# Merging the one-hot transpose and the slot-weight product of the expert gather into one float32r matmul per node tile

A Trainium2 kernel in raw Bass, reviewed for correctness before it was run.

## The reference

~~~python
import numpy as np
import jax
import jax.numpy as jnp
def _softmax(x, axis=-1):
    return jax.nn.softmax(x, axis=axis)
def _gelu(x):
    return jax.nn.gelu(x, approximate=True)
def _silu(x):
    return jax.nn.silu(x)
def _sigmoid(x):
    return jax.nn.sigmoid(x)
def _layernorm(x, axis=-1, eps=1e-05):
    m = jnp.mean(x, axis=axis, keepdims=True)
    v = jnp.var(x, axis=axis, keepdims=True)
    return (x - m) / jnp.sqrt(v + eps)
def _scatter_add(tgt, idx, src, axis=0):
    return tgt.at[idx].add(src)
def _segment_sum(src, seg, n):
    return jax.ops.segment_sum(src, seg, n)
kernel_name = 'mk_gnn_ffn_d2_gnn_r32_28da9c'
def setup_inputs(seed: int=0):
    np.random.seed(seed)
    _w = jnp.asarray
    def _rec_inputs():
        import jax
        import jax.numpy as jnp
        _gk = jax.random.key(seed)
        x = -0.0002928 + 1 * jax.random.normal(jax.random.fold_in(_gk, 1), (256, 512), jnp.float32)
        _s = jax.random.randint(jax.random.fold_in(_gk, 2), (2048,), 0, 256, jnp.int32)
        _d = jax.random.randint(jax.random.fold_in(_gk, 3), (2048,), 0, 256, jnp.int32)
        _loop = jnp.arange(256, dtype=jnp.int32)
        src = jnp.concatenate([_s, _d, _loop])
        dst = jnp.concatenate([_d, _s, _loop])
        _o = jnp.argsort(dst, stable=True)
        src = src[_o]
        dst = dst[_o]
        edge_attr_128 = 0.000283511 + 1.00007 * jax.random.normal(jax.random.fold_in(_gk, 11), (4352, 128), jnp.float32)
        return (x, src, dst, edge_attr_128)
    x, src, dst, edge_attr_128 = _rec_inputs()
    def _L0_gnn_setup():
        import jax, jax.numpy as jnp
        import numpy as np
        N = 256
        D = 512
        E = 8192
        STEPS = 3
        key = jax.random.key(seed)
        k1, k2, k3 = jax.random.split(key, 3)
        x = jax.random.normal(k1, (N, D), dtype=jnp.float32)
        edge_index = jax.random.randint(k2, (2, E), 0, N, dtype=jnp.int32)
        W = jax.random.normal(k3, (D, D), dtype=jnp.float32) / np.sqrt(D)
        b = jnp.zeros((D,), dtype=jnp.float32)
        diffusion_weights = jnp.ones((STEPS + 1,), dtype=jnp.float32) / (STEPS + 1)
        return {'x': x, 'edge_index': edge_index, 'W': W, 'b': b, 'diffusion_weights': diffusion_weights}
    _L0_gnn_all = _L0_gnn_setup()
    _L0_gnn_in = {k: v for k, v in _L0_gnn_all.items() if k in ('W', 'b', 'diffusion_weights')}
    del _L0_gnn_all
    def _L0_ffn_setup():
        import jax, jax.numpy as jnp
        import numpy as np
        E = 8
        TOP_K = 2
        D = 512
        H = 1024
        B, S = (16, 128)
        key = jax.random.key(seed)
        ks = jax.random.split(key, 10)
        sd = lambda fan_in: 1.0 / np.sqrt(fan_in)
        x = jax.random.normal(ks[0], (B, S, D), dtype=jnp.float32)
        gw1 = jax.random.uniform(ks[1], (D, D // 2), jnp.float32, -sd(D), sd(D))
        gb1 = jnp.zeros((D // 2,), jnp.float32)
        gw2 = jax.random.uniform(ks[2], (D // 2, E), jnp.float32, -sd(D // 2), sd(D // 2))
        gb2 = jnp.zeros((E,), jnp.float32)
        we1 = jax.random.uniform(ks[3], (E, D, H), jnp.float32, -sd(D), sd(D))
        be1 = jnp.zeros((E, H), jnp.float32)
        we2 = jax.random.uniform(ks[4], (E, H, D), jnp.float32, -sd(H), sd(H))
        be2 = jnp.zeros((E, D), jnp.float32)
        return {'x': x, 'gw1': gw1, 'gb1': gb1, 'gw2': gw2, 'gb2': gb2, 'we1': we1, 'be1': be1, 'we2': we2, 'be2': be2}
    _L0_ffn_all = _L0_ffn_setup()
    _L0_ffn_in = {k: v for k, v in _L0_ffn_all.items() if k in ('gw1', 'gb1', 'gw2', 'gb2', 'we1', 'be1', 'we2', 'be2')}
    del _L0_ffn_all
    def _L1_gnn_setup():
        import jax, jax.numpy as jnp
        import numpy as np
        N, E = (10000, 150000)
        HD, ED = (512, 128)
        BN_EPS = 1e-05
        key = jax.random.key(seed)
        ks = jax.random.split(key, 16)
        s = 0.02
        return {'h': jax.random.normal(ks[0], (N, HD), jnp.float32), 'edge_index': jax.random.randint(ks[1], (2, E), 0, N, jnp.int32), 'edge_attr': jax.random.normal(ks[2], (E, ED), jnp.float32), 'W1': jax.random.normal(ks[3], (HD, HD + ED), jnp.float32) * s, 'b1': jnp.zeros((HD,), jnp.float32), 'W2': jax.random.normal(ks[4], (HD, HD), jnp.float32) * s, 'b2': jnp.zeros((HD,), jnp.float32), 'W_ih': jax.random.normal(ks[5], (3 * HD, HD), jnp.float32) * s, 'W_hh': jax.random.normal(ks[6], (3 * HD, HD), jnp.float32) * s, 'b_ih': jnp.zeros((3 * HD,), jnp.float32), 'b_hh': jnp.zeros((3 * HD,), jnp.float32), 'gamma': jnp.ones((HD,), jnp.float32), 'beta': jnp.zeros((HD,), jnp.float32), 'run_mean': jnp.zeros((HD,), jnp.float32), 'run_var': jnp.ones((HD,), jnp.float32)}
    _L1_gnn_all = _L1_gnn_setup()
    _L1_gnn_in = {k: v for k, v in _L1_gnn_all.items() if k in ('W1', 'b1', 'W2', 'b2', 'W_ih', 'W_hh', 'b_ih', 'b_hh', 'gamma', 'beta', 'run_mean', 'run_var')}
    del _L1_gnn_all
    def _L1_ffn_setup():
        import jax, jax.numpy as jnp
        import numpy as np
        S, B, I, O, H, E, K = (128, 32, 512, 512, 512, 8, 2)
        def _expert(x_seq, Wi, Wh, b, Wo, bo):
            Bsz = x_seq.shape[1]
            Hd = Wh.shape[0]
            def step(carry, xt):
                h, c = carry
                gates = xt @ Wi + h @ Wh + b
                i_, f_, g_, o_ = jnp.split(gates, 4, axis=-1)
                c = jax.nn.sigmoid(f_) * c + jax.nn.sigmoid(i_) * jnp.tanh(g_)
                h = jax.nn.sigmoid(o_) * jnp.tanh(c)
                return ((h, c), h @ Wo + bo)
            init = (jnp.zeros((Bsz, Hd), x_seq.dtype), jnp.zeros((Bsz, Hd), x_seq.dtype))
            _, ys = jax.lax.scan(step, init, x_seq)
            return ys
        key = jax.random.key(seed)
        ks = jax.random.split(key, 6)
        s = 0.02
        return {'x': jax.random.normal(ks[0], (S, B, I), dtype=jnp.float32), 'router_w': jax.random.normal(ks[1], (I, E), dtype=jnp.float32) * s, 'router_b': jnp.zeros((E,), dtype=jnp.float32), 'Wi': jax.random.normal(ks[2], (E, I, 4 * H), dtype=jnp.float32) * s, 'Wh': jax.random.normal(ks[3], (E, H, 4 * H), dtype=jnp.float32) * s, 'b': jnp.zeros((E, 4 * H), dtype=jnp.float32), 'Wo': jax.random.normal(ks[4], (E, H, O), dtype=jnp.float32) * s, 'bo': jnp.zeros((E, O), dtype=jnp.float32)}
    _L1_ffn_all = _L1_ffn_setup()
    _L1_ffn_in = {k: v for k, v in _L1_ffn_all.items() if k in ('router_w', 'router_b', 'Wi', 'Wh', 'b', 'Wo', 'bo')}
    del _L1_ffn_all
    return {'x': x, 'src': src, 'dst': dst, 'edge_attr_128': edge_attr_128, 'L0_gnn_W': _L0_gnn_in['W'], 'L0_gnn_b': _L0_gnn_in['b'], 'L0_gnn_diffusion_weights': _L0_gnn_in['diffusion_weights'], 'L0_ffn_gw1': _L0_ffn_in['gw1'], 'L0_ffn_gb1': _L0_ffn_in['gb1'], 'L0_ffn_gw2': _L0_ffn_in['gw2'], 'L0_ffn_gb2': _L0_ffn_in['gb2'], 'L0_ffn_we1': _L0_ffn_in['we1'], 'L0_ffn_be1': _L0_ffn_in['be1'], 'L0_ffn_we2': _L0_ffn_in['we2'], 'L0_ffn_be2': _L0_ffn_in['be2'], 'L1_gnn_W1': _L1_gnn_in['W1'], 'L1_gnn_b1': _L1_gnn_in['b1'], 'L1_gnn_W2': _L1_gnn_in['W2'], 'L1_gnn_b2': _L1_gnn_in['b2'], 'L1_gnn_W_ih': _L1_gnn_in['W_ih'], 'L1_gnn_W_hh': _L1_gnn_in['W_hh'], 'L1_gnn_b_ih': _L1_gnn_in['b_ih'], 'L1_gnn_b_hh': _L1_gnn_in['b_hh'], 'L1_gnn_gamma': _L1_gnn_in['gamma'], 'L1_gnn_beta': _L1_gnn_in['beta'], 'L1_gnn_run_mean': _L1_gnn_in['run_mean'], 'L1_gnn_run_var': _L1_gnn_in['run_var'], 'L1_ffn_router_w': _L1_ffn_in['router_w'], 'L1_ffn_router_b': _L1_ffn_in['router_b'], 'L1_ffn_Wi': _L1_ffn_in['Wi'], 'L1_ffn_Wh': _L1_ffn_in['Wh'], 'L1_ffn_b': _L1_ffn_in['b'], 'L1_ffn_Wo': _L1_ffn_in['Wo'], 'L1_ffn_bo': _L1_ffn_in['bo']}
def reference(x, src, dst, edge_attr_128, L0_gnn_W, L0_gnn_b, L0_gnn_diffusion_weights, L0_ffn_gw1, L0_ffn_gb1, L0_ffn_gw2, L0_ffn_gb2, L0_ffn_we1, L0_ffn_be1, L0_ffn_we2, L0_ffn_be2, L1_gnn_W1, L1_gnn_b1, L1_gnn_W2, L1_gnn_b2, L1_gnn_W_ih, L1_gnn_W_hh, L1_gnn_b_ih, L1_gnn_b_hh, L1_gnn_gamma, L1_gnn_beta, L1_gnn_run_mean, L1_gnn_run_var, L1_ffn_router_w, L1_ffn_router_b, L1_ffn_Wi, L1_ffn_Wh, L1_ffn_b, L1_ffn_Wo, L1_ffn_bo):
    import jax
    import jax.numpy as jnp
    def _L0_gnn_ref(x, edge_index, W, b, diffusion_weights):
        import jax, jax.numpy as jnp
        import numpy as np
        N = 256
        D = 512
        E = 8192
        STEPS = 3
        h = x @ W + b
        row, col = (edge_index[0], edge_index[1])
        adj = jnp.zeros((N, N), dtype=h.dtype)
        adj = adj.at[row, col].set(1.0)
        adj = adj.at[col, row].set(1.0)
        adj = adj + jnp.eye(N, dtype=h.dtype)
        row_sum = adj.sum(axis=1, keepdims=True)
        adj = adj / jnp.maximum(row_sum, 1.0)
        out = diffusion_weights[0] * h
        cur = h
        for i in range(STEPS):
            cur = adj @ cur
            out = out + diffusion_weights[i + 1] * cur
        return jax.nn.relu(out)
    def _L0_ffn_ref(x, gw1, gb1, gw2, gb2, we1, be1, we2, be2):
        import jax, jax.numpy as jnp
        import numpy as np
        E = 8
        TOP_K = 2
        D = 512
        H = 1024
        B, S = (16, 128)
        b, s, d = x.shape
        xf = x.reshape(-1, d)
        T = xf.shape[0]
        gate_logits = jax.nn.relu(xf @ gw1 + gb1) @ gw2 + gb2
        gate_weights = jax.nn.softmax(gate_logits, axis=-1)
        top_w, top_idx = jax.lax.top_k(gate_weights, TOP_K)
        top_w = jax.nn.softmax(top_w, axis=-1)
        combine = jnp.zeros((T, E), dtype=xf.dtype)
        combine = combine.at[jnp.arange(T)[:, None], top_idx].add(top_w)
        out = jnp.zeros_like(xf)
        for e in range(E):
            h = jax.nn.gelu(xf @ we1[e] + be1[e], approximate=False)
            y = h @ we2[e] + be2[e]
            out = out + combine[:, e:e + 1] * y
        return out.reshape(b, s, d)
    def _L1_gnn_ref(h, edge_index, edge_attr, W1, b1, W2, b2, W_ih, W_hh, b_ih, b_hh, gamma, beta, run_mean, run_var):
        import jax, jax.numpy as jnp
        import numpy as np
        N, E = (10000, 150000)
        HD, ED = (512, 128)
        BN_EPS = 1e-05
        src, dst = (edge_index[0], edge_index[1])
        m_in = jnp.concatenate([h[src], edge_attr], axis=1)
        m = jax.nn.relu(m_in @ W1.T + b1) @ W2.T + b2
        agg = jax.ops.segment_sum(m, dst, num_segments=h.shape[0])
        gi = agg @ W_ih.T + b_ih
        gh = h @ W_hh.T + b_hh
        i_r, i_z, i_n = jnp.split(gi, 3, axis=1)
        h_r, h_z, h_n = jnp.split(gh, 3, axis=1)
        r = jax.nn.sigmoid(i_r + h_r)
        z = jax.nn.sigmoid(i_z + h_z)
        n = jnp.tanh(i_n + r * h_n)
        h_new = (1.0 - z) * n + z * h
        bn = gamma * (h_new - run_mean) * jax.lax.rsqrt(run_var + BN_EPS) + beta
        return h + bn
    def _L1_ffn_ref(x, router_w, router_b, Wi, Wh, b, Wo, bo):
        import jax, jax.numpy as jnp
        import numpy as np
        S, B, I, O, H, E, K = (128, 32, 512, 512, 512, 8, 2)
        def _expert(x_seq, Wi, Wh, b, Wo, bo):
            Bsz = x_seq.shape[1]
            Hd = Wh.shape[0]
            def step(carry, xt):
                h, c = carry
                gates = xt @ Wi + h @ Wh + b
                i_, f_, g_, o_ = jnp.split(gates, 4, axis=-1)
                c = jax.nn.sigmoid(f_) * c + jax.nn.sigmoid(i_) * jnp.tanh(g_)
                h = jax.nn.sigmoid(o_) * jnp.tanh(c)
                return ((h, c), h @ Wo + bo)
            init = (jnp.zeros((Bsz, Hd), x_seq.dtype), jnp.zeros((Bsz, Hd), x_seq.dtype))
            _, ys = jax.lax.scan(step, init, x_seq)
            return ys
        S_, B_, I_ = x.shape
        N = S_ * B_
        flat_x = x.reshape(N, I_)
        logits = flat_x @ router_w + router_b
        top_vals, top_idx = jax.lax.top_k(logits, K)
        rw = jax.nn.softmax(top_vals, axis=1)
        mask = (top_idx.T[:, None, :] == jnp.arange(E)[None, :, None]).astype(x.dtype)
        expert_x = (mask[..., None] * flat_x[None, None]).reshape(K, E, S_, B_, I_)
        run_e = jax.vmap(_expert, in_axes=(0, 0, 0, 0, 0, 0))
        run_ke = jax.vmap(run_e, in_axes=(0, None, None, None, None, None))
        out = run_ke(expert_x, Wi, Wh, b, Wo, bo)
        out = out.reshape(K, E, N, -1)
        y = jnp.einsum('ken,nk,keno->no', mask, rw, out)
        return y.reshape(S_, B_, -1)
    edge_index = jnp.stack([src, dst])
    x = x + _L0_gnn_ref(_layernorm(x, axis=-1), edge_index, L0_gnn_W, L0_gnn_b, L0_gnn_diffusion_weights)
    x = x + _L0_ffn_ref(_layernorm(x, axis=-1)[None], L0_ffn_gw1, L0_ffn_gb1, L0_ffn_gw2, L0_ffn_gb2, L0_ffn_we1, L0_ffn_be1, L0_ffn_we2, L0_ffn_be2)[0]
    x = x + _L1_gnn_ref(_layernorm(x, axis=-1), edge_index, edge_attr_128, L1_gnn_W1, L1_gnn_b1, L1_gnn_W2, L1_gnn_b2, L1_gnn_W_ih, L1_gnn_W_hh, L1_gnn_b_ih, L1_gnn_b_hh, L1_gnn_gamma, L1_gnn_beta, L1_gnn_run_mean, L1_gnn_run_var)
    x = x + _L1_ffn_ref(_layernorm(x, axis=-1)[None], L1_ffn_router_w, L1_ffn_router_b, L1_ffn_Wi, L1_ffn_Wh, L1_ffn_b, L1_ffn_Wo, L1_ffn_bo)[0]
    return x
_drawn_inputs = setup_inputs
def setup_inputs(seed=0):
    import zlib
    import numpy as np
    out = dict(_drawn_inputs(seed))
    spreads = {'L0_gnn_b': (0.0, 0.1),
     'L0_gnn_diffusion_weights': (0.25, 0.6),
     'L0_ffn_gb1': (0.0, 0.1),
     'L0_ffn_gb2': (0.0, 0.1),
     'L0_ffn_be1': (0.0, 0.328),
     'L0_ffn_be2': (0.0, 0.1),
     'L1_gnn_b1': (0.0, 0.1),
     'L1_gnn_b2': (0.0, 0.1),
     'L1_gnn_b_ih': (0.0, 0.448),
     'L1_gnn_b_hh': (0.0, 0.606),
     'L1_gnn_gamma': (1.0, 0.2),
     'L1_gnn_beta': (0.0, 0.1),
     'L1_gnn_run_mean': (0.0, 0.1),
     'L1_gnn_run_var': (1.0, 0.57),
     'L1_ffn_router_b': (0.0, 0.542),
     'L1_ffn_b': (0.0, 0.8),
     'L1_ffn_bo': (0.0, 0.29)}
    factors = {'L1_ffn_Wi': 4.658, 'L1_ffn_Wo': 4.539}
    for name, (base, spread) in spreads.items():
        noise = np.random.default_rng([zlib.crc32(name.encode()), seed]).standard_normal(out[name].shape)
        drawn = base * np.exp(spread * noise) if base else spread * noise
        out[name] = jnp.asarray(drawn.astype(out[name].dtype))
    for name, factor in factors.items():
        out[name] = (out[name] * factor).astype(out[name].dtype)
    return out
~~~

## The kernel before

This version passed the check below.

Parts that the change does not touch are left out, as marked.

~~~python
import numpy as np
import concourse.bass as bass
from concourse import mybir
from contextlib import ExitStack
P = 128
T = 256
NT = T // P
D = 512
KB = D // P
E = 8
MORE = 2 * T // (P + 1)
EDGES = 4352
ET = EDGES // P
C = 512
EPS = 1e-5
RAW = 4
SPL = 4
HOT0 = 16
GRP = 4
NG = -(-ET // GRP)
HOT1 = 5
GATH = 5
SUMS = 2
MSG = 3
EAHEAD = 3
EBANKS = 4
FFN_IN, FFN_OUT = 2, 2
LSTM_IN, LSTM_OUT = 3, 1
def moe_order(layer, n_in, n_out):
    order = []
    for step in range(E + 1):
        if step < E:
            order += [(layer, "in", step, c) for c in range(n_in)]
        if step >= 1:
            order += [(layer, "out", step - 1, c) for c in range(n_out)]
    return order
FFN_ORDER = moe_order("ffn", FFN_IN, FFN_OUT)
LSTM_ORDER = moe_order("lstm", LSTM_IN, LSTM_OUT)
EC = FFN_IN + FFN_OUT
GNN_ORDER = [("gnn", "W1")] + [("gnn", "Whh", g) for g in range(3)] + [("gnn", "W2")] \
    + [("gnn", "Wih", g) for g in range(3)]
ORDER = [("L0", "W")] + FFN_ORDER + GNN_ORDER + LSTM_ORDER
CHUNK = {key: n for n, key in enumerate(ORDER)}
# ... lines 44 to 46 left out
STORE = [("L0", "W")] + moe_store("ffn", FFN_IN) + GNN_ORDER + moe_store("lstm", LSTM_IN)
PLACE = {key: n for n, key in enumerate(STORE)}
def build(nc, A, out, node_rows):
    f32, f32r, bf16, i32, u32 = (mybir.dt.float32, mybir.dt.float32r, mybir.dt.bfloat16,
                                 mybir.dt.int32, mybir.dt.uint32)
    ALU = mybir.AluOpType
    ACT = mybir.ActivationFunctionType
    AX = mybir.AxisListType.X
    ctx = ExitStack()
    with ctx:
        def sb(name, shape, dt=f32, stack=ctx):
            return stack.enter_context(nc.sbuf_tensor(name, shape, dt))
        def sem(name):
            return ctx.enter_context(nc.semaphore(name))
# ... lines 61 to 68 left out
        eye2 = sb("eye2", [P, NT, T])
        ident = eye2[:, 0, 0:P]
        src_i = sb("src_i", [P, ET], i32)
        dst_i = sb("dst_i", [P, ET], i32)
# ... lines 73 to 79 left out
        iota_b = sb("iota_b", [P, T], bf16)
        more_i = [sb(f"more_i{i}", [P, 1 + MORE], i32) for i in range(2)]
        rw = sb("rw", [P, KB, E])
        gb = sb("gb", [P, 2, E])
# ... lines 84 to 93 left out
            g0_xT_lo = sb("g0_xT_lo", [P, NT, KB, P], f32r, st)
            g0_h = sb("g0_h", [P, NT, D], f32, st)
            g0_cur = sb("g0_cur", [P, NT, D], f32, st)
            g0_wh = sb("g0_wh", [P, 3, NT, D], f32, st)
            g0_hi = sb("g0_hi", [P, NT, D], f32r, st)
            g0_lo = sb("g0_lo", [P, NT, D], f32r, st)
            g0_b = sb("g0_b", [P, D], f32, st)
            g0_w = sb("g0_w", [P, 4], f32, st)
        with ExitStack() as st:
            xn_hi = sb("xn_hi", [P, NT, D], f32r, st)
            xn_lo = sb("xn_lo", [P, NT, D], f32r, st)
            xe_hi = sb("xe_hi", [P, KB, P], f32r, st)
            xe_lo = sb("xe_lo", [P, KB, P], f32r, st)
            act3 = sb("act3", [P, 3, C], f32, st)
            hT_hi = sb("hT_hi", [P, 2 * KB, P], f32r, st)
            hT_lo = sb("hT_lo", [P, 2 * KB, P], f32r, st)
            y_hi = sb("y_hi", [P, D], f32r, st)
            y_lo = sb("y_lo", [P, D], f32r, st)
            G = sb("G", [P, 2, NT, P], f32r, st)
            GT = sb("GT", [P, 3, T], f32r, st)
            wslot = sb("wslot", [P, 3], f32, st)
            sel_v = sb("sel_v", [2 * E, E, P], f32, st)
            sel_a = sb("sel_a", [2 * E, E, P], f32, st)
            sel = sb("sel", [2 * E, E, P], f32r, st)
            b_hi = sb("b_hi", [2 * E, 3 * C], f32r, st)
            b_rows = sb("b_rows", [2 * E, 3 * C], f32r, st)
            alpha = sb("alpha", [2 * E, 1], f32, st)
            hid = sb("hid", [P, 2, T], f32, st)
            lg = sb("lg", [P, NT, E], f32, st)
            pr = sb("pr", [P, NT, E], f32, st)
            red = sb("red", [P, NT], f32, st)
            red2 = sb("red2", [P, NT], f32, st)
            top = sb("top", [P, NT, 8], f32, st)
            topi = sb("topi", [P, NT, 8], u32, st)
            topf = sb("topf", [P, NT, 8], f32, st)
            tw = sb("tw", [P, NT, 4], f32, st)
            oh = sb("oh", [P, NT, 2, E], f32, st)
            mask = sb("mask", [P, NT, E], f32, st)
            comb = sb("comb", [P, NT, E], f32, st)
            combT = sb("combT", [E, T], f32, st)
            posm = sb("posm", [P, NT, E], f32, st)
            penal = sb("penal", [P, NT, E], f32, st)
            tri = sb("tri", [P, T], f32, st)
            over = sb("over", [P, E], f32, st)
            rank = sb("rank", [P, E], f32, st)
            picked = sb("picked", [P, MORE, E], f32, st)
            prod = sb("prod", [P, 2 * NT, E], f32, st)
            ids = sb("ids", [P, 1 + MORE], f32, st)
            more_pc = sb("more_pc", [P, MORE, 2 * NT], f32, st)
            sel_m = sb("sel_m", [2 * E, 2, P], f32, st)
            sel_more = sb("sel_more", [2 * E, MORE, P], f32r, st)
            b_raw = sb("b_raw", [2 * E, 3 * C], f32, st)
            b_out = sb("b_out", [E, D], f32, st)
# ... lines 147 to 187 left out
        B = [ctx.enter_context(nc.psum_tensor(f"bank{i}", [P, C], f32)) for i in range(8)]
# ... lines 189 to 210 left out
        class Chain:
            def __init__(self, eng, s):
                self.eng, self.s, self.n = eng, s, 0
            def __call__(self, ins):
                self.n += 1
                ins.then_inc(self.s, 1)
                self.eng.wait_ge(self.s, self.n)
        def further_jobs(eng, number, before, job):
            def run_from(e):
                if e + 1 == E + MORE:
# ... lines 221 to 291 left out
        def _(sp):
# ... lines 293 to 304 left out
            def more(run):
# ... lines 306 to 317 left out
                for job in range(MORE):
                    with sp.If(number > job):
                        sp.wait_ge(run.more_lo, EC * (job + 1))
            def edge_attr(g):
                if g >= 3:
# ... lines 323 to 341 left out
        def _(pool):
            pool.iota(iota_t[:, :], [[1, T]], base=0, channel_multiplier=0,
                      allow_small_or_imprecise_dtypes=True).then_inc(iota_ok, 1)
            pool.iota(node_id[:, :], [[P, NT]], base=0, channel_multiplier=1,
                      allow_small_or_imprecise_dtypes=True).then_inc(iota_ok, 1)
            pool.dma_start(g0_b[:, :], A["L0_gnn_b"].partition_broadcast(P)).then_inc(par0, 16)
            pool.dma_start(g0_w[:, :], A["L0_gnn_diffusion_weights"].partition_broadcast(P)).then_inc(par0, 16)
# ... lines 349 to 371 left out
            pool.wait_ge(par2, 16 * 7)
            pool.tensor_scalar(g2v[:, :], g2v[:, :], EPS, None, ALU.add).then_inc(g1["bn"], 1)
            root(1)
            pool.wait_ge(layer_done, 1)
            pool.iota(sel_v[:, :, :], [[-1, E], [0, P]], base=0, channel_multiplier=1,
                      allow_small_or_imprecise_dtypes=True).then_inc(gate["par"], 1)
            pool.wait_ge(g1["bn"], 3)
            bn_link(pool.tensor_tensor(g2s[:, :], g2s[:, :], g2v[:, :], ALU.mult))
# ... lines 380 to 384 left out
            pool.iota(g1_it[:, :, :], [[0, 3], [0, P]], base=0, channel_multiplier=1,
                      allow_small_or_imprecise_dtypes=True).then_inc(gate["par"], 1)
            for n in range(NT):
                pool.wait_ge(g1["a_sb"], n + 1)
# ... lines 389 to 404 left out
            for n in range(NT):
                bn_link(pool.tensor_tensor(x[:, n, :], x[:, n, :], g2b[:, :], ALU.add))
                pool.tensor_tensor(x[:, n, :], x[:, n, :], xn[:, n, :], ALU.add).then_inc(g1["x_base"], 1)
            root(3)
            pool.iota(sel_v[:, :, :], [[-1, E], [0, P]], base=0, channel_multiplier=1,
                      allow_small_or_imprecise_dtypes=True).then_inc(gate["par"], 1)
            moe_params(A["lstm_b"], A["L1_ffn_bo"])
        @block.scalar
        def _(act):
# ... lines 414 to 432 left out
            def experts(run):
# ... lines 434 to 438 left out
                def outputs(e):
                    act.wait_ge(*run.used(run.last_out(e)))
                    act.wait_ge(run.gt_sb, e + 1)
                    act.activation(y_hi[:, :], B[7][:, :], ACT.Copy,
                                   scale=wslot[:, e % 3:e % 3 + 1]).then_inc(run.y_cut, 1)
                def turned(e):
                    for b in range(run.banks_h):
# ... lines 446 to 484 left out
                def before(followed):
                    if followed:
                        more_cuts(run.end, run.last_out(E - 2) + SPL + 1)
                    outputs(E - 1)
                def job(e, followed):
                    more_cuts(run.last_out(E - 2) + SPL + 1 if e == E else run.chunk("out", e, 0),
                              run.last_out(e) + 1)
# ... lines 492 to 590 left out
        def _(dve):
            link = Chain(dve, dve_chain)
            def cut_lo(n):
                dve.wait_ge(hi_cut, n + 1)
                dve.tensor_tensor(wlo[n % SPL][:, :, :], raw[n % RAW][:, :, :],
                                  whi[n % SPL][:, :, :].bitcast(f32), ALU.subtract).then_inc(lo_cut, 1)
            def more_lo(run, q):
                dve.wait_ge(run.more_hi, q - run.end + 1)
                dve.tensor_tensor(wlo[q % SPL][:, :, :], raw[q % RAW][:, :, :],
                                  whi[q % SPL][:, :, :].bitcast(f32), ALU.subtract).then_inc(run.more_lo, 1)
            done = [0]
            def cut_to(n):
# ... lines 603 to 605 left out
            def layernorm(layer):
# ... lines 607 to 611 left out
                link(ins)
                dve.tensor_scalar(var_eps[:, :], mv[:, :, 1], EPS, None, ALU.add).then_inc(var_ok, 1)
                dve.wait_ge(rstd_ok, layer + 1)
                for n in range(NT):
                    dve.tensor_scalar(xn[:, n, :], x[:, n, :], mv[:, n, 0:1], rstd[:, n:n + 1],
                                      ALU.subtract, ALU.mult).then_inc(xn_ok, 1)
            dve.wait_ge(iota_ok, 2)
            for n in range(NT):
# ... lines 620 to 629 left out
            for n in range(NT):
                dve.wait_ge(g0["xT_hi"], n + 1)
                dve.tensor_tensor(g0_xT_lo[:, n, :, :], quarters(B[5 - n]),
                                  g0_xT_hi[:, n, :, :].bitcast(f32), ALU.subtract).then_inc(xt_sb, 1)
            def edge_hots(first, last):
                for t in range(first, last):
# ... lines 636 to 643 left out
            for n in range(NT):
                both_tiles(dve, n, g0["h_ps"], 1, 0)
                link(dve.tensor_tensor(g0_h[:, n, :], B[2 + n][:, :], g0_b[:, :], ALU.add))
                dve.tensor_scalar(g0_cur[:, n, :], g0_h[:, n, :], g0_w[:, 3:4], None,
                                  ALU.mult).then_inc(g0["cur"], 1)
            edge_hots(HOT0, ET)
            for n in range(NT):
                dve.wait_ge(g0["cut"], n + 1)
                dve.tensor_tensor(g0_lo[:, n, :], g0_cur[:, n, :], g0_hi[:, n, :].bitcast(f32),
                                  ALU.subtract).then_inc(g0["lo"], 1)
            dve.wait_ge(g0["used"], ET)
            for n in range(NT):
# ... lines 656 to 658 left out
            for n in range(NT):
                ins = dve.tensor_tensor(g0_sum[:, n, :], B[6][:, n * T:(n + 1) * T], g0_cnt[:, n, :], ALU.add)
            link(ins)
            for n in range(NT):
                dve.scalar_tensor_tensor(out=g0_adj[:, n, :], in0=g0_sum[:, n, :], scalar=1.0,
                                         in1=eye2[:, n, :], op0=ALU.min, op1=ALU.add).then_inc(g0["adj"], 1)
            dve.wait_ge(g0["adj"], NT)
            link(dve.tensor_reduce(g0_rs[:, :], g0_adj[:, :, :].bitcast(f32), AX, ALU.add))
            link(dve.tensor_scalar(g0_rs[:, :], g0_rs[:, :], 1.0, None, ALU.max))
            link(dve.reciprocal(g0_rinv[:, :], g0_rs[:, :]))
            dve.wait_ge(g0["wh"], 3 * NT)
            for i in range(3):
                for n in range(NT):
                    dve.wait_ge(g0["ps"], NT * i + n + 1)
                    dve.scalar_tensor_tensor(out=g0_cur[:, n, :], in0=B[diffusion_bank(i, n)][:, :],
                                             scalar=g0_rinv[:, n:n + 1], in1=g0_wh[:, i, n, :],
                                             op0=ALU.mult, op1=ALU.add).then_inc(g0["cur"], 1)
                    if i < 2:
                        dve.wait_ge(g0["cut"], NT * (i + 1) + n + 1)
                        dve.tensor_tensor(g0_lo[:, n, :], g0_cur[:, n, :], g0_hi[:, n, :].bitcast(f32),
                                          ALU.subtract).then_inc(g0["lo"], 1)
                    else:
                        dve.wait_ge(g0["cur"], NT * 3 + n + 1)
                        link(dve.scalar_tensor_tensor(out=x[:, n, :], in0=g0_cur[:, n, :], scalar=0.0,
                                                      in1=x[:, n, :], op0=ALU.max, op1=ALU.add))
                if i == 0:
                    dve.tensor_reduce(deg[:, :], B[6][:, :].rearrange("p (n t) -> p n t", n=NT), AX, ALU.add)
                if i < 2:
                    cut_to(2 + i)
            dve.drain().then_inc(layer_done, 1)
            def gating(nth):
                layernorm(2 * nth - 1)
                dve.tensor_scalar(tri[:, 0:P], iota_t[:, 0:P], node_id[:, 0:1], None, ALU.is_gt)
                dve.memset(tri[:, P:T], 1.0)
                cut_to(SPL if nth == 1 else CHUNK[LSTM_ORDER[0]] + 3)
                dve.wait_ge(gate["xn_cut"], 2 * nth - 1)
                dve.tensor_tensor(xn_lo[:, :, :], xn[:, :, :], xn_hi[:, :, :].bitcast(f32), ALU.subtract)
                dve.wait_ge(par1, PAR1[0])
                dve.wait_ge(gate["lg_ps"], nth)
                ps = B[6][:, 0:NT * E].rearrange("p (n e) -> p n e", n=NT)
                dst = lg if nth == 1 else pr
                link(dve.tensor_tensor(dst[:, :, :], ps, gb[:, nth - 1:nth, :].to_broadcast([P, NT, E]), ALU.add))
                if nth == 1:
                    link(dve.tensor_reduce(red[:, :], lg[:, :, :], AX, ALU.max))
                    dve.tensor_tensor(lg[:, :, :], lg[:, :, :],
                                      red[:, :].unsqueeze(2).to_broadcast([P, NT, E]), ALU.subtract)\
                       .then_inc(gate["shift"], 1)
                    dve.wait_ge(gate["exp"], 1)
                    link(dve.tensor_reduce(red2[:, :], pr[:, :, :], AX, ALU.add))
                    link(dve.reciprocal(red[:, :], red2[:, :]))
                    link(dve.tensor_tensor(pr[:, :, :], pr[:, :, :],
                                           red[:, :].unsqueeze(2).to_broadcast([P, NT, E]), ALU.mult))
                for m in range(NT):
                    ins = dve.max(top[:, m, :], pr[:, m, :])
                link(ins)
                for m in range(NT):
                    ins = dve.max_index(topi[:, m, :], top[:, m, :], pr[:, m, :])
                link(ins)
                dve.tensor_tensor(tw[:, :, 0], top[:, :, 1], top[:, :, 0], ALU.subtract).then_inc(gate["d"], 1)
                link(dve.tensor_copy(topf[:, :, :], topi[:, :, :]))
                link(dve.tensor_tensor(oh[:, :, :, :],
                                       iota_t[:, 0:E].unsqueeze(1).unsqueeze(1).to_broadcast([P, NT, 2, E]),
                                       topf[:, :, 0:2].unsqueeze(3).to_broadcast([P, NT, 2, E]), ALU.is_equal))
                dve.tensor_tensor(mask[:, :, :], oh[:, :, 0, :], oh[:, :, 1, :], ALU.add)\
                   .then_inc(gate["mask"], 1)
                dve.wait_ge(gate["mask"], nth)
                dve.tensor_scalar(penal[:, :, :], mask[:, :, :], -1000.0, 1000.0, ALU.mult, ALU.add)
                dve.wait_ge(gate["dexp"], nth)
                link(dve.tensor_scalar(tw[:, :, 2], tw[:, :, 1], 1.0, None, ALU.add))
                link(dve.reciprocal(tw[:, :, 2], tw[:, :, 2]))
                link(dve.tensor_tensor(tw[:, :, 3], tw[:, :, 1], tw[:, :, 2], ALU.mult))
                link(dve.tensor_tensor(oh[:, :, :, :], oh[:, :, :, :],
                                       tw[:, :, 2:4].unsqueeze(3).to_broadcast([P, NT, 2, E]), ALU.mult))
                link(dve.tensor_tensor(comb[:, :, :], oh[:, :, 0, :], oh[:, :, 1, :], ALU.add))
                dve.wait_ge(gate["pos_ps"], nth)
                ps = B[6][:, 32:32 + NT * E].rearrange("p (n e) -> p n e", n=NT)
                link(dve.tensor_tensor(posm[:, :, :], ps, penal[:, :, :], ALU.add))
                dve.tensor_scalar(over[:, :], B[6][:, 64:64 + E], float(P), None, ALU.is_gt).then_inc(gate["route"], 1)
            def bias_rows(nth):
                dve.wait_ge(gate["par"], 1 if nth == 1 else 3)
                link(dve.tensor_scalar(sel_a[:, :, :], sel_v[:, :, :], 0.0, None, ALU.is_equal))
                dve.scalar_tensor_tensor(out=sel[:, :, :], in0=sel_v[:, :, :], scalar=float(E),
                                         in1=sel_a[:, :, :], op0=ALU.is_equal, op1=ALU.max)
                link(dve.tensor_scalar(alpha[:, :], node_id[0:2 * E, 0:1], float(E), -1.0, ALU.is_ge, ALU.mult))
                n = (2 if nth == 1 else 3) * C
                dve.wait_ge(gate["xn_cut"], 2 * nth)
                dve.scalar_tensor_tensor(out=b_rows[:, 0:n], in0=b_hi[:, 0:n].bitcast(f32),
                                         scalar=alpha[:, 0:1], in1=b_raw[:, 0:n],
                                         op0=ALU.mult, op1=ALU.add).then_inc(gate["rows"], 1)
            def more_experts(nth):
                dve.wait_ge(gate["route"], nth)
                link(dve.tensor_tensor_scan(rank[:, :], tri[:, P:P + E], over[:, :], 0.0, ALU.mult, ALU.add))
                for job in range(MORE):
                    link(dve.scalar_tensor_tensor(out=picked[:, job, :], in0=rank[:, :], scalar=job + 1.0,
                                                  in1=over[:, :], op0=ALU.is_equal, op1=ALU.mult))
                    link(dve.tensor_tensor(prod[:, 0, :], picked[:, job, :], iota_t[:, 0:E], ALU.mult))
                    link(dve.tensor_reduce(ids[:, 1 + job:2 + job], prod[:, 0, :], AX, ALU.add))
                link(dve.tensor_copy(ids[:, 0:1], rank[:, E - 1:E]))
                dve.tensor_copy(more_i[nth - 1][:, :], ids[:, :]).then_inc(gate["more"], 1)
                dve.wait_ge(gate["more"], nth)
            def experts(run):
                more_link = Chain(dve, more_chain[run.layer])
                def cuts(upto):
                    cut_to(min(upto, run.base + len(run.order)))
                def build_g(e):
                    if e >= 2:
                        dve.wait_ge(run.turn_ps, e - 1)
                    for n in range(NT):
                        slot = posm[:, n, e:e + 1] if e < E else more_pc[:, e - E, n:n + 1]
                        ins = dve.tensor_scalar(G[:, e % 2, n, :], iota_t[:, 0:P] if e < E else iota_t[:, P:T],
                                                slot, None, ALU.is_equal)
                    ins.then_inc(run.g_built, 1)
                def xe(e):
                    dve.wait_ge(run.xe_cut, 2 * e + 1)
                    dve.tensor_tensor(xe_lo[:, :, :], quarters(B[6]), xe_hi[:, :, :].bitcast(f32),
                                      ALU.subtract).then_inc(run.xe_cut, 1)
                    dve.wait_ge(run.turn_ps, e + 1)
                    dve.tensor_copy(GT[:, e % 3, :], B[5][:, 0:T])
                    dve.tensor_copy(wslot[:, e % 3:e % 3 + 1], B[5][:, T:T + 1]).then_inc(run.gt_sb, 1)
                def outputs(e):
                    dve.wait_ge(run.y_cut, 2 * e + 1)
                    dve.wait_ge(run.gt_sb, e + 1)
                    dve.scalar_tensor_tensor(out=y_lo[:, :], in0=B[7][:, :], scalar=wslot[:, e % 3:e % 3 + 1],
                                             in1=y_hi[:, :].bitcast(f32), op0=ALU.mult,
                                             op1=ALU.subtract).then_inc(run.y_cut, 1)
                def turned(e):
                    for b in range(run.banks_h):
                        dve.wait_ge(run.hT_hi, run.banks_h * e + b + 1)
                        dve.tensor_tensor(hT_lo[:, KB * b:KB * b + KB, :], quarters(B[5 - b]),
                                          hT_hi[:, KB * b:KB * b + KB, :].bitcast(f32),
                                          ALU.subtract).then_inc(run.hT_lo, 1)
                def results(e):
                    if run.layer == 1:
                        if e + 1 < E:
                            cuts(run.chunk("in", e, 0) + SPL + 1)
                        dve.wait_ge(run.gates, 4 * e + 2)
                        dve.tensor_tensor(act3[:, 0, :], act3[:, 0, :], act3[:, 1, :], ALU.mult)\
                           .then_inc(run.h_ok, 1)
                        if e + 1 < E:
                            cuts(run.chunk("in", e, 1) + SPL + 1)
                        dve.wait_ge(run.gates, 4 * e + 4)
                        dve.tensor_tensor(act3[:, 2, :], act3[:, 2, :], act3[:, 1, :], ALU.mult)\
                           .then_inc(run.h_ok, 1)
                def more_cuts(first, upto):
                    for q in range(max(first, run.end), upto):
                        more_lo(run, q)
                def prepare(e):
                    job = e - E
                    for n in range(NT):
                        for i, table in enumerate((posm, comb)):
                            ins = dve.tensor_tensor(prod[:, NT * i + n, :], table[:, n, :],
                                                    picked[:, job, :], ALU.mult)
                    more_link(ins)
                    more_link(dve.tensor_reduce(more_pc[:, job, :], prod[:, :, :], AX, ALU.add))
                    expert = ids[0:2 * E, 1 + job:2 + job]
                    dve.tensor_scalar(sel_m[:, 0, :], sel_v[:, 0, :], expert, None, ALU.is_equal)
                    more_link(dve.tensor_scalar(sel_m[:, 1, :], sel_v[:, 0, :], float(E), expert,
                                                ALU.subtract, ALU.is_equal))
                    more_link(dve.tensor_tensor(sel_more[:, job, :], sel_m[:, 0, :], sel_m[:, 1, :], ALU.max))
                    build_g(e)
                build_g(0)
                build_g(1)
                bias_rows(run.layer + 1)
                xe(0)
                cuts(run.base + SPL)
                comb_turned(run.layer + 1)
                more_experts(run.layer + 1)
                number = dve.value_load(more_i[run.layer][0:1, 0:1], min_val=0, max_val=MORE)
                for step in range(E):
                    if step >= 2:
                        outputs(step - 2)
                    if step >= 1:
                        turned(step - 1)
                    if step >= 2:
                        cuts(run.last_out(step - 2) + SPL + 1)
                    results(step)
# ... lines 835 to 850 left out
                def before(followed):
# ... lines 852 to 854 left out
                    if not followed:
                        dve.wait_ge(run.sum_ps, E)
                def job(e, followed):
                    if followed:
                        prepare(e + 1)
# ... lines 860 to 868 left out
                    if not followed:
                        dve.wait_ge(run.sum_ps, e + 1)
                further_jobs(dve, number, before, job)
                for n in range(NT):
                    ins = dve.tensor_tensor(x[:, n, :], x[:, n, :], B[n][:, :], ALU.add)
# ... lines 874 to 884 left out
            for n in range(NT):
                dve.tensor_tensor(g1_xT_lo[:, n, :, :], quarters(B[5 - n]),
                                  g1_xT_hi[:, n, :, :].bitcast(f32), ALU.subtract).then_inc(xt_sb, 1)
            cut_to(first + 2)
            dve.wait_ge(gate["par"], 2)
# ... lines 890 to 896 left out
            for n in range(NT):
                both_tiles(dve, n, g1["a_ps"], 1, CHUNK[("gnn", "W1")])
                dve.tensor_tensor(A_sb[:, n, :], B[2 + n][:, :], b1[:, :], ALU.add).then_inc(g1["a_sb"], 1)
            dve.wait_ge(g1["rows"], 1)
            dve.scalar_tensor_tensor(out=gb_rows[:, :], in0=gb_rows[:, :].bitcast(f32),
                                     scalar=galpha[:, 0:1], in1=gb_raw[:, :],
                                     op0=ALU.mult, op1=ALU.add).then_inc(g1["rows"], 1)
            cut_to(first + SPL)
            dve.wait_ge(g1["w1e_hi"], 1)
            dve.tensor_tensor(w1e_lo[:, :], w1e[:, :], w1e_hi[:, :].bitcast(f32), ALU.subtract)\
               .then_inc(g1["w1e_lo"], 1)
            def ea_cut(g):
                n = min(GRP, ET - g * GRP) * P
                dve.wait_ge(g1["ea_hi"], g + 1)
                dve.tensor_tensor(ea_lo[:, g % 2, 0:n], ea[:, g % 3, 0:n],
                                  ea_hi[:, g % 2, 0:n].bitcast(f32), ALU.subtract).then_inc(g1["ea_lo"], 1)
            ea_cut(0)
            ea_cut(1)
            cut_to(first + SPL + 1)
            def m_cut(t):
                dve.wait_ge(g1["m_hi"], t + 1)
                dve.scalar_tensor_tensor(out=m_lo[:, t % MSG, :], in0=mp[:, t % SUMS, :], scalar=0.0,
                                         in1=m_hi[:, t % MSG, :].bitcast(f32), op0=ALU.max,
                                         op1=ALU.subtract).then_inc(g1["m_lo"], 1)
            def hot(t):
                if t >= HOT1:
# ... lines 923 to 943 left out
            for n in range(NT):
                dve.wait_ge(g1["aT"], NT)
                dve.tensor_tensor(aT_lo[:, n, :, :], quarters(B[6 + n]),
                                  aT_hi[:, n, :, :].bitcast(f32), ALU.subtract).then_inc(g1["aT"], 1)
            cut_to(first + 2 * SPL - 1)
            for n in range(NT):
# ... lines 950 to 953 left out
            for n in range(NT):
                dve.wait_ge(g1["aT"], 3 * NT)
                dve.tensor_tensor(aT_lo[:, n, :, :], quarters(B[6 + n]),
                                  aT_hi[:, n, :, :].bitcast(f32), ALU.subtract).then_inc(g1["aT"], 1)
            cut_to(first + 2 * SPL)
            for n in range(NT):
# ... lines 960 to 988 left out
        def _(pe):
# ... lines 990 to 1050 left out
            def gating(nth):
# ... lines 1052 to 1069 left out
                pe.wait_ge(gate["mask"], nth)
                pe.matmul(B[6][:, 32:32 + E], tri[:, 0:P], mask[:, 0, :], start=True, stop=True)
                pe.matmul(B[6][:, 32 + E:32 + 2 * E], tri[:, P:T], mask[:, 0, :], start=True, stop=False)
                pe.matmul(B[6][:, 32 + E:32 + 2 * E], tri[:, 0:P], mask[:, 1, :], start=False, stop=True)
                pe.matmul(B[6][:, 64:64 + E], tri[:, P:T], mask[:, 0, :], start=True, stop=False)
                pe.matmul(B[6][:, 64:64 + E], tri[:, P:T], mask[:, 1, :], start=False, stop=True)\
                  .then_inc(gate["pos_ps"], 1)
            def turn_comb(nth):
                pe.wait_ge(gate["route"], nth)
                for n in range(NT):
                    ins = pe.matmul(B[7][0:E, n * P:(n + 1) * P], comb[:, n, :], ident, start=True, stop=True)
                ins.then_inc(gate["combT"], 1)
            def biases(nth):
                pe.wait_ge(gate["combT"], 2 * nth)
                for n in range(NT):
                    pe.matmul(B[n][:, :], combT[:, n * P:(n + 1) * P], b_out[:, :], start=True, stop=False,
                              skip_group_check=True)
            def experts(run):
                def gather(e):
                    pe.wait_ge(run.g_built, e + 1)
                    if e >= 1:
                        pe.wait_ge(run.xe_cut, 2 * e)
                        pe.wait_ge(run.gt_sb, e)
                        if e >= 2:
                            pe.wait_ge(run.hT_lo, run.banks_h * (e - 1))
                    for k in range(KB):
                        for n in range(NT):
                            pe.matmul(quarters(B[6])[:, k, :], xn_hi[:, n, k * P:(k + 1) * P],
                                      G[:, e % 2, n, :], start=n == 0, stop=False)
                            ins = pe.matmul(quarters(B[6])[:, k, :], xn_lo[:, n, k * P:(k + 1) * P],
                                            G[:, e % 2, n, :], start=False, stop=n == NT - 1)
                    ins.then_inc(run.gather_ps, 1)
                    for n in range(NT):
                        pe.transpose(B[5][:, n * P:(n + 1) * P], G[:, e % 2, n, :].bitcast(f32), ident)
                    for n in range(NT):
                        weight = comb[:, n, e:e + 1] if e < E else more_pc[:, e - E, NT + n:NT + n + 1]
                        ins = pe.matmul(B[5][:, T:T + 1], G[:, e % 2, n, :].bitcast(f32),
                                        weight, start=n == 0, stop=n == NT - 1)
                    ins.then_inc(run.turn_ps, 1)
                def first_product(e):
                    pe.wait_ge(run.xe_cut, 2 * e + 1)
                    for c in range(run.n_in):
                        if e >= 1 and c == 0:
                            pe.wait_ge(run.h_ok, 2 * e)
                        q = run.chunk("in", e, c)
                        pe.wait_ge(*run.lo(q))
                        rows = sel[:, e, :] if e < E else sel_more[:, e - E, :]
                        product(B[2 + c][:, :], xe_hi, xe_lo, q, 0, (run.xe_cut, 2 * e + 2), True, False)
                        if e == 0 and c == 0:
                            pe.wait_ge(gate["rows"], run.layer + 1)
                        ins = pe.matmul(B[2 + c][:, :], rows, b_rows[:, c * C:(c + 1) * C],
                                        start=False, stop=True)
                        ins.then_inc(run.used(q)[0], 1)
                def weighted_sum(e):
                    pe.wait_ge(run.y_cut, 2 * e + 2)
                    pe.wait_ge(run.gt_sb, e + 1)
                    for n in range(NT):
                        lhs = GT[:, e % 3, n * P:(n + 1) * P]
                        pe.matmul(B[n][:, :], lhs, y_hi[:, :], start=False, stop=False,
                                  skip_group_check=True)
                        ins = pe.matmul(B[n][:, :], lhs, y_lo[:, :], start=False,
                                        stop=e >= E - 1, skip_group_check=True)
                    ins.then_inc(run.sum_ps, 1)
                def second_product(e):
# ... lines 1134 to 1142 left out
                def turn_h(e, gathered):
                    pe.wait_ge(run.h_ok, 2 * (e + 1))
                    pe.wait_ge(run.gt_sb, gathered)
                    for b in range(run.banks_h):
                        for k in range(KB):
                            h = act3[:, b if run.layer == 0 else 2, k * P:(k + 1) * P]
                            ins = pe.transpose(quarters(B[5 - b])[:, k, :], h, ident)
                        ins.then_inc(run.hT_ps, 1)
                gather(0)
                turn_comb(run.layer + 1)
                for step in range(E):
# ... lines 1154 to 1160 left out
                    else:
                        pe.wait_ge(gate["more"], run.layer + 1)
                        number = pe.value_load(more_i[run.layer][0:1, 0:1], min_val=0, max_val=MORE)
                        with pe.If(number > 0):
                            gather(E)
                    if step >= 1:
                        second_product(step - 1)
                    if step == E - 1:
                        with pe.If(number > 0):
                            pe.wait_ge(run.gt_sb, E + 1)
                    turn_h(step, min(step + 2, E))
                weighted_sum(E - 2)
                second_product(E - 1)
                def before(followed):
                    if followed:
                        first_product(E)
                    weighted_sum(E - 1)
                def job(e, followed):
                    if followed:
                        gather(e + 1)
                        pe.wait_ge(run.gt_sb, e + 2)
                    turn_h(e, e + 1)
                    second_product(e)
# ... lines 1184 to 1277 left out
def kernel(**inputs):
# ... lines 1279 to 1320 left out
    aps = {n[3:-5]: nc.dram_tensor(n, v.shape, _mybir.dt.from_np(v.dtype), kind="ExternalInput").ap()
           for n, v in arrays.items()}
    out = nc.dram_tensor("out_0_dram", (T, D), _mybir.dt.float32, kind="ExternalOutput").ap()
    node_rows = nc.dram_tensor("node_rows", (T, D), _mybir.dt.float32).ap()
# ... lines 1325 to 1328 left out
~~~

## The change

Each gather used to transpose the one-hot `G` with two fp32 transposes and then form the slot weights with two one-column fp32 matmuls. The change keeps a constant operand `turner` holding, per node tile, the identity followed by the combine weights of all eleven jobs, split into a float32r high part and a low part. One float32r matmul per tile then gives the transposed one-hot and every job's weights. The vector engine copies the transpose into `GT` and reduces the four relevant columns into `wslot`.

~~~diff
--- before.py
+++ after.py
@@ -14,8 +14,10 @@
 C = 512
 EPS = 1e-5
 RAW = 4
 SPL = 4
+WJ = E + MORE
+TURN = P + 2 * WJ
 HOT0 = 16
 GRP = 4
 NG = -(-ET // GRP)
 HOT1 = 5
@@ -111,8 +113,9 @@
             y_lo = sb("y_lo", [P, D], f32r, st)
             G = sb("G", [P, 2, NT, P], f32r, st)
             GT = sb("GT", [P, 3, T], f32r, st)
             wslot = sb("wslot", [P, 3], f32, st)
+            turner = sb("turner", [P, NT, TURN], f32r, st)
             sel_v = sb("sel_v", [2 * E, E, P], f32, st)
             sel_a = sb("sel_a", [2 * E, E, P], f32, st)
             sel = sb("sel", [2 * E, E, P], f32r, st)
             b_hi = sb("b_hi", [2 * E, 3 * C], f32r, st)
@@ -689,8 +692,10 @@
             def gating(nth):
                 layernorm(2 * nth - 1)
                 dve.tensor_scalar(tri[:, 0:P], iota_t[:, 0:P], node_id[:, 0:1], None, ALU.is_gt)
                 dve.memset(tri[:, P:T], 1.0)
+                for n in range(NT):
+                    dve.tensor_copy(turner[:, n, 0:P], ident)
                 cut_to(SPL if nth == 1 else CHUNK[LSTM_ORDER[0]] + 3)
                 dve.wait_ge(gate["xn_cut"], 2 * nth - 1)
                 dve.tensor_tensor(xn_lo[:, :, :], xn[:, :, :], xn_hi[:, :, :].bitcast(f32), ALU.subtract)
                 dve.wait_ge(par1, PAR1[0])
@@ -729,8 +734,11 @@
                 link(dve.tensor_tensor(tw[:, :, 3], tw[:, :, 1], tw[:, :, 2], ALU.mult))
                 link(dve.tensor_tensor(oh[:, :, :, :], oh[:, :, :, :],
                                        tw[:, :, 2:4].unsqueeze(3).to_broadcast([P, NT, 2, E]), ALU.mult))
                 link(dve.tensor_tensor(comb[:, :, :], oh[:, :, 0, :], oh[:, :, 1, :], ALU.add))
+                link(dve.tensor_copy(turner[:, :, P:P + E], comb[:, :, :]))
+                dve.tensor_tensor(turner[:, :, P + WJ:P + WJ + E], comb[:, :, :],
+                                  turner[:, :, P:P + E].bitcast(f32), ALU.subtract)
                 dve.wait_ge(gate["pos_ps"], nth)
                 ps = B[6][:, 32:32 + NT * E].rearrange("p (n e) -> p n e", n=NT)
                 link(dve.tensor_tensor(posm[:, :, :], ps, penal[:, :, :], ALU.add))
                 dve.tensor_scalar(over[:, :], B[6][:, 64:64 + E], float(P), None, ALU.is_gt).then_inc(gate["route"], 1)
@@ -772,10 +780,12 @@
                     dve.wait_ge(run.xe_cut, 2 * e + 1)
                     dve.tensor_tensor(xe_lo[:, :, :], quarters(B[6]), xe_hi[:, :, :].bitcast(f32),
                                       ALU.subtract).then_inc(run.xe_cut, 1)
                     dve.wait_ge(run.turn_ps, e + 1)
-                    dve.tensor_copy(GT[:, e % 3, :], B[5][:, 0:T])
-                    dve.tensor_copy(wslot[:, e % 3:e % 3 + 1], B[5][:, T:T + 1]).then_inc(run.gt_sb, 1)
+                    turned_g = B[5][:, 0:NT * TURN].rearrange("p (n c) -> p n c", n=NT)
+                    dve.tensor_copy(GT[:, e % 3, :].rearrange("p (n t) -> p n t", n=NT), turned_g[:, :, 0:P])
+                    dve.tensor_reduce(wslot[:, e % 3:e % 3 + 1], turned_g[:, :, P + e:TURN:WJ],
+                                      mybir.AxisListType.XY, ALU.add).then_inc(run.gt_sb, 1)
                 def outputs(e):
                     dve.wait_ge(run.y_cut, 2 * e + 1)
                     dve.wait_ge(run.gt_sb, e + 1)
                     dve.scalar_tensor_tensor(out=y_lo[:, :], in0=B[7][:, :], scalar=wslot[:, e % 3:e % 3 + 1],
@@ -809,8 +819,12 @@
                             ins = dve.tensor_tensor(prod[:, NT * i + n, :], table[:, n, :],
                                                     picked[:, job, :], ALU.mult)
                     more_link(ins)
                     more_link(dve.tensor_reduce(more_pc[:, job, :], prod[:, :, :], AX, ALU.add))
+                    weight = more_pc[:, job, NT:2 * NT]
+                    more_link(dve.tensor_copy(turner[:, :, P + e], weight))
+                    dve.tensor_tensor(turner[:, :, P + WJ + e], weight, turner[:, :, P + e].bitcast(f32),
+                                      ALU.subtract)
                     expert = ids[0:2 * E, 1 + job:2 + job]
                     dve.tensor_scalar(sel_m[:, 0, :], sel_v[:, 0, :], expert, None, ALU.is_equal)
                     more_link(dve.tensor_scalar(sel_m[:, 1, :], sel_v[:, 0, :], float(E), expert,
                                                 ALU.subtract, ALU.is_equal))
@@ -1099,13 +1113,10 @@
                             ins = pe.matmul(quarters(B[6])[:, k, :], xn_lo[:, n, k * P:(k + 1) * P],
                                             G[:, e % 2, n, :], start=False, stop=n == NT - 1)
                     ins.then_inc(run.gather_ps, 1)
                     for n in range(NT):
-                        pe.transpose(B[5][:, n * P:(n + 1) * P], G[:, e % 2, n, :].bitcast(f32), ident)
-                    for n in range(NT):
-                        weight = comb[:, n, e:e + 1] if e < E else more_pc[:, e - E, NT + n:NT + n + 1]
-                        ins = pe.matmul(B[5][:, T:T + 1], G[:, e % 2, n, :].bitcast(f32),
-                                        weight, start=n == 0, stop=n == NT - 1)
+                        ins = pe.matmul(B[5][:, n * TURN:(n + 1) * TURN], G[:, e % 2, n, :],
+                                        turner[:, n, :], start=True, stop=True)
                     ins.then_inc(run.turn_ps, 1)
                 def first_product(e):
                     pe.wait_ge(run.xe_cut, 2 * e + 1)
                     for c in range(run.n_in):
~~~

## The check

The check is the build for the chip, then a run in the instruction-level simulator with its race detector on. The run must end, and the outputs must be finite and agree with the reference within bounds. The ways it can end:

A. it passes
B. a data race: two accesses to the same memory (SBUF, PSUM or DRAM) that nothing orders, a PSUM bank conflict among them
C. a semaphore race: a wait that different increments can meet, or an increment or clear that is not ordered with a wait and can change what the wait sees
D. deadlock or hang: instructions wait on each other for ever, whether the build finds the cycle, the simulator stops, or the run times out
E. NaN or inf turns up in an output or on the way
F. wrong values: finite, but they differ from the reference by more than the check allows
G. a read of memory that was never written or still holds another tile's data, or an access out of bounds
H. the build refuses the kernel: no space, an operand or instruction that the hardware rules do not allow, or a check of the builder such as low-precision accumulation
I. the chip stops the program with an error

## The review, before the run

**Sizes.** `MORE` = 512 // 129 = 3, so `WJ` = 11 and `TURN` = 150. Two tiles take 300 fp32 columns of `B[5]`, inside the 512 of one bank. `turner` adds 1200 bytes per partition. The total SBUF load is not visible, so a refusal for space cannot be fully excluded.

**Indices.** `P + e:TURN:WJ` gives columns 128+e and 139+e for every e from 0 to 10. At e = 10 these are 138 and 149, so the count is always 2. The `XY` reduction covers [P, 2, 2] into [P, 1]. `prepare` writes `P + e` and `P + WJ + e` for e = 8..10, matching that slice. `more_pc[:, job, NT:2 * NT]` is the `comb` half, as before.

**Numerics.** `G` and the identity are 0 or 1, exact in float32r. The weight is restored as high plus low, and a slot has one nonzero node at most. Safe.

**PSUM.** Both matmuls use `start=True, stop=True`. The Trainium skill's page on PSUM says a first matmul clears written bits across its bank, not data, so tile 1 leaves tile 0's columns intact. `gather(e)` still waits on `run.gt_sb` and `run.hT_lo` before reusing `B[5]`. `gt_sb` now rides on the reduction, the last vector read of those columns.

**Vector to tensor ordering.** The identity, high and low writes all precede `build_g(0)` in the vector queue, and `gather(0)` waits on `run.g_built`. The high part is linked before the low part reads it. In `prepare`, `more_link` does the same and `build_g(e)` publishes both writes. The extra links only lengthen the vector engine's private chains.

**Never-assigned columns.** At the first gather, columns 136–138 and 147–149 of each tile have no writer through `turner`, yet `turner[:, n, :]` reads all 150. A moving column affects only its own output column, and `xe(e)` for e below 8 reads none of those six.

Their contents matter if the simulator objects to the read. `turner` starts about 35.9 KB into the second allocation stack. The first stack holds at least 34.8 KB from `g0_xT_lo` onward, plus `g0_xT_hi`, presumably just before it. The bytes therefore fall on finite layer-0 data such as `g0_hi`, `g0_lo` or `g0_b`. NaN is unlikely, but a tracker of stale ownership would refuse the read.

**Overlay lifetime.** The identity copies sit beside the `tri` writes, after `layernorm`. By then the vector engine has drained and has waited for the diffusion products and the cuts. For the second MoE layer the gating rewrites the identity and base weights after the GNN layer. Tensors later in that stack move by about 1200 bytes, and their visible writes follow `layer_done` or `root(3)`.

**Least trusted place: `prepare(E)`.** Every gather reads all job columns, so separate columns per job no longer protect a write from an earlier gather. `prepare(E)` writes columns 136 and 147 before `build_g(E)` waits, and that wait covers only `gather(E - 2)`. The write is safe if the vector engine has already run `xe(E - 1)`, which waits for `turn_ps` ≥ E. If `prepare(E)` comes before `xe(E - 1)` at step E-2, it races with `gather(E - 1)`.

That call is in the omitted lines. Placing it at step E-1 with `xe(E)`, or after `xe(E - 1)`, makes it ordered. Later jobs should be sound: `job(e)` calls `prepare(e + 1)`, and `gather(e)` should already have been consumed by `xe(e)`. The router bias spread makes `number > 0` likely, so this branch probably runs.

**Dtypes.** Both matmul operands are float32r, N = 150 is even, and the second tile's 600-byte offset is a multiple of 8. No new semaphore is added and, outside the vector engine's private chains, no wait count changes.

Chances: A 48, B 19, C 1, D 2, E 7, F 3, G 13, H 6, I 1.

Forecast: A.

## The result

The version read memory that it had not written, or went out of bounds.

~~~text
RuntimeError: Attempt to read data for sbuf tensor turner (id: 67) accessed memory that's potentially conflicting with
  - g0_cur (line 60, 
~~~

## The repair

A later version passed the same check. Against the failing version:

~~~diff
--- before.py
+++ after.py
@@ -689,18 +689,20 @@
                 if i < 2:
                     cut_to(2 + i)
             dve.drain().then_inc(layer_done, 1)
             def gating(nth):
                 layernorm(2 * nth - 1)
                 dve.tensor_scalar(tri[:, 0:P], iota_t[:, 0:P], node_id[:, 0:1], None, ALU.is_gt)
                 dve.memset(tri[:, P:T], 1.0)
                 for n in range(NT):
                     dve.tensor_copy(turner[:, n, 0:P], ident)
+                dve.tensor_scalar(turner[:, :, P:TURN], iota_t[:, 0:2 * WJ].unsqueeze(1).to_broadcast([P, NT, 2 * WJ]),
+                                  0.0, None, ALU.mult)
                 cut_to(SPL if nth == 1 else CHUNK[LSTM_ORDER[0]] + 3)
                 dve.wait_ge(gate["xn_cut"], 2 * nth - 1)
                 dve.tensor_tensor(xn_lo[:, :, :], xn[:, :, :], xn_hi[:, :, :].bitcast(f32), ALU.subtract)
                 dve.wait_ge(par1, PAR1[0])
                 dve.wait_ge(gate["lg_ps"], nth)
                 ps = B[6][:, 0:NT * E].rearrange("p (n e) -> p n e", n=NT)
                 dst = lg if nth == 1 else pr
                 link(dve.tensor_tensor(dst[:, :, :], ps, gb[:, nth - 1:nth, :].to_broadcast([P, NT, E]), ALU.add))
                 if nth == 1:
~~~

## Why

**The fault.** `turner` is read more widely than it has been written. It is allocated as `turner = sb("turner", [P, NT, TURN], f32r, st)`, with `WJ = E + MORE` = 11 and `TURN = P + 2 * WJ` = 150 columns per node tile.

Three statements write it before the first gather:
- `dve.tensor_copy(turner[:, n, 0:P], ident)` writes columns 0–127.
- `turner[:, :, P:P + E]` takes the high part of `comb`, columns 128–135.
- `turner[:, :, P + WJ:P + WJ + E]` takes the low part, columns 139–146.

That makes 144 of 150 columns. Columns 136–138 and 147–149 belong to the `MORE` = 3 further jobs. Only `prepare(e)`, with e from 8 to 10, writes them, one pair of each tile per call.

**The order of events.** `gating` writes the 144 columns. `build_g(0)` releases `gather(0)` through `run.g_built`. There `pe.matmul(B[5][:, n * TURN:(n + 1) * TURN], G[:, e % 2, n, :], turner[:, n, :], start=True, stop=True)` takes all 150 columns as its moving operand, so six of them were never written as `turner`.

The vector engine reads `turner` only at columns it has just written. The gather matmul is therefore the only reader that can meet the gap.

`turner` comes from the second allocation stack, opened after the block that holds the layer-0 tensors has closed. It reuses their bytes. By the message, bytes that the read took still belonged to `g0_cur`, and the simulator refuses a read such as this matmul's when the bytes still belong to an earlier tensor. Hence the report that `turner` accessed memory "potentially conflicting with" `g0_cur`.

By the printed shapes, `turner` starts 35,852 bytes into its stack, padding aside, and the first gap begins 544 bytes later. `g0_cur` begins 8,192 bytes after `g0_xT_lo`. The two meet if roughly 24 to 29 KB of tensors stand before `g0_xT_lo`, provided both stacks start at one address. Those declarations are left out, so the message, not the arithmetic, identifies the tensor.

**The repair.** Its one added statement writes `turner[:, :, P:TURN]`, all 22 weight columns of both tiles, with `iota_t` times 0.0. It stands in `gating`, after the identity copies and ahead of the `comb` copies in the same vector queue. Every byte the matmul takes from `turner` has thus been written before `build_g(0)` signals. `gating` serves both MoE layers, so the columns are also reset for the second one.

The repair removes the read of foreign bytes at its source. It changes no result by design: `xe(e)` reduces only `turned_g[:, :, P + e:TURN:WJ]`, which for e below 8 avoids the six columns. For a further job, `prepare` has replaced its own pair by then. The repair diff contains no other change.

**Not settled.** The message is cut off, so other overlapped tensors may follow in its list, and it does not name the instruction or its trip. The repaired version passed with `prepare` unchanged. Whether `number > 0` held in that run is not shown, so the pass tests the order of the `prepare(E)` write against `gather(E - 1)` only if that branch ran.

## On a chip

Probably no harm: the matmul computes `lhsT.T @ rhs` (the Trainium skill, TensorE), so a stale moving column reaches only its own column of `B[5]`, and `xe(e)` does not read the product of a job's column pair before `prepare` has filled that pair. In this kernel the simulator's ownership check objects, not the arithmetic. This rests on that page and the visible code; no chip run is shown.

## The review in hindsight

The review found the exact fault and chose another letter. It named the six columns, noted that "`turner[:, n, :]` reads all 150", and wrote that "a tracker of stale ownership would refuse the read". It then gave G 13 and forecast A.

The step that went wrong is the small weight given to a sentence whose second half was right: "NaN is unlikely, but a tracker of stale ownership would refuse the read." The paragraph weighed whether the leftover bytes were finite and whether their products were used. Neither question matters to a check on ownership. Nothing in the code closed the suspicion: no statement writes columns 136–138 or 147–149 before `gather(0)`, and `turner` is drawn from the reused stack `st`. Having worked out that the bytes "fall on finite layer-0 data", the review had the failing condition in hand.

It instead gave "Least trusted place" to `prepare(E)`, which depends on left-out lines, while the gap could be proved from visible ones. It listed `g0_hi`, `g0_lo` or `g0_b` as the overlapped tensors, and the message named `g0_cur`. That guess rested on declarations that are left out and carries no blame.

## What to carry to other kernels

When several small operands are packed into one wide tensor that every trip reads whole, add up the distinct columns written before the first read and compare the sum with the width read; here it was 144 against 150. Columns filled only by later or conditional work need an initial write, even if their results are thrown away. In reused SBUF the leftover bytes being finite is no defence for a read such as this matmul's: the simulator refuses it when the bytes still belong to an earlier tensor.
